# A change to a kernel

A Trainium2 kernel in Tile for eight cores. Each change is traced through the code before it is run; then its result is given, and at the end why.

## The inputs

From the reference program:

~~~python
kernel_name = 'mk_xattn_ffn_d1_seqx_r4_040e11'
~~~

The reference program's inputs, by name, type and shape, before any split over the cores:

~~~text
x: bfloat16 [128, 128, 256]
ctx_1024: bfloat16 [128, 128, 256]
L0_xattn_Wq: bfloat16 [256, 256]
L0_xattn_bq: bfloat16 [256]
L0_xattn_Wk: bfloat16 [256, 256]
L0_xattn_bk: bfloat16 [256]
L0_xattn_Wv: bfloat16 [256, 256]
L0_xattn_bv: bfloat16 [256]
L0_xattn_Wo: bfloat16 [256, 256]
L0_xattn_bo: bfloat16 [256]
L0_ffn_router_w: bfloat16 [32, 256]
L0_ffn_router_b: bfloat16 [32]
L0_ffn_weights1: bfloat16 [32, 256, 64]
L0_ffn_bias1: bfloat16 [32, 64]
L0_ffn_weights2: bfloat16 [32, 64, 256]
L0_ffn_bias2: bfloat16 [32, 256]
~~~

## The kernel

This version passes the check below.

~~~python
import numpy as np
import ml_dtypes
import concourse.bass as bass
import concourse.tile as tile
from concourse import mybir
from concourse.libnrt import PhysicalAddress
from concourse.replica_groups import get_dma_mask_from_physical, logical_to_physical_core_id
BF = mybir.dt.bfloat16
F32 = mybir.dt.float32
I32 = mybir.dt.int32
AF = mybir.ActivationFunctionType
ALU = mybir.AluOpType
AX = mybir.AxisListType
P = 128
T = 16
D = 256
E = 32
G = 4
PHASES = ((0, 12, 128), (12, 16, 64))
XROWS = 8192
ALLC = ("core_a", "core_b", "hbm")
def input_shard_spec():
    return {"x": (ALLC, None, None), "ctx_1024": (ALLC, None, None)}
def _np_bf(a):
    return np.ascontiguousarray(np.asarray(a, dtype=np.float32).astype(ml_dtypes.bfloat16))
def kernel(tc, ins, outs):
    nc = tc.nc
    out = outs[0]
    x, ctx = ins["x"], ins["ctx_1024"]
    ident_d = nc.inline_tensor(_np_bf(np.eye(P)), name="c_ident")
    tri_d = nc.inline_tensor(_np_bf(np.triu(np.ones((P, P)), 1)), name="c_tri")
    par = (np.arange(P) // 16) % 2
    mask_d = nc.inline_tensor(np.stack([par == 0, par == 1], 1).astype(np.float32), name="c_mask")
    sel = np.zeros((P, P), np.float32)
    sel[0] = 1
    sel[64] = 1
    sel_d = nc.inline_tensor(_np_bf(sel), name="c_sel")
    sel64 = np.zeros((P, P), np.float32)
    sel64[0, :64] = 1
    sel64[64, 64:] = 1
    sel64_d = nc.inline_tensor(_np_bf(sel64), name="c_sel64")
    eb = np.stack([np.arange(E) * 128, np.arange(E) * 64])
    ebase_d = nc.inline_tensor(np.tile(eb[None], (P, 1, 1)).astype(np.float32), name="c_ebase")
    with (
        tc.sbuf_pool(name="const", bufs=1) as ap,
        tc.sbuf_pool(name="wk", bufs=2) as wk,
        tc.psum_pool(name="psS", bufs=2) as psS,
        tc.psum_pool(name="psA", bufs=1) as psA,
        tc.psum_pool(name="psM", bufs=3) as psM,
    ):
        xs = [nc.dram_tensor("xs_scratch%d" % k, (XROWS, D), BF) for k in range(2)]
        ys = [nc.dram_tensor("ys_scratch%d" % k, (XROWS, D), BF) for k in range(2)]
        ident = ap.tile([P, P], BF, name="ident")
        tri = ap.tile([P, P], BF, name="tri")
        ones = ap.tile([P, P], BF, name="ones")
        selt = ap.tile([P, P], BF, name="selt")
        selt64 = ap.tile([P, P], BF, name="selt64")
        mask = ap.tile([P, 2], F32, name="mask")
        ebase = ap.tile([P, 2, E], F32, name="ebase")
        w1 = ap.tile([P, E, 2, 64], BF, name="w1")
        w2 = ap.tile([P, 16, D], BF, name="w2")
        b2p = ap.tile([P, 16, D], BF, name="b2p")
        b1t = ap.tile([P, 16], F32, name="b1t")
        b1b = ap.tile([P, 16], BF, name="b1b")
        x2 = ap.tile([P, T, D], BF, name="x2")
        destf = ap.tile([P, T], F32, name="destf")
        desti = ap.tile([P, T], I32, name="desti")
        land = [ap.tile([P, 7, G * D], BF, name="land%d" % g) for g in range(4)]
        x_sb = ap.tile([P, T, D], BF, name="x_sb")
        c_sb = ap.tile([P, T, D], BF, name="c_sb")
        zt = ap.tile([P, 4 * D], BF, name="zt")
        nc.sync.dma_start(ident[:], ident_d[:, :])
        wsb = {}
        for n in ("Wq", "Wk", "Wv", "Wo"):
            wsb[n] = ap.tile([P, 2, D], BF, name="w_" + n)
        def ldw(eng, n):
            eng.dma_start(wsb[n][:], ins["L0_xattn_" + n][:, :].rearrange("(k p) d -> p k d", p=P))
        def ldx(g, n=G):
            s = slice(g * G, g * G + n)
            nc.sync.dma_start(x_sb[:, s, :], x[s, :, :].rearrange("b p d -> p b d"))
        def ldc(g, n=G):
            s = slice(g * G, g * G + n)
            nc.scalar.dma_start(c_sb[:, s, :], ctx[s, :, :].rearrange("b p d -> p b d"))
        ldx(0)
        ldc(0)
        ldw(nc.sync, "Wq")
        ldw(nc.scalar, "Wk")
        ldw(nc.scalar, "Wv")
        rw_sb = ap.tile([E, D], BF, name="rw_sb")
        nc.scalar.dma_start(rw_sb[:], ins["L0_ffn_router_w"][:, :])
        cols = {}
        cbt = ap.tile([P, 4, 2], BF, name="cbt")
        cft = ap.tile([P, 4, 2], F32, name="cft")
        for k, n in enumerate(("bq", "bk", "bv", "bo")):
            nc.gpsimd.dma_start(cbt[:, k, :], ins["L0_xattn_" + n][:].rearrange("(k p) -> p k", p=P))
            cols[n] = cft[:, k, :]
        nc.gpsimd.dma_start(mask[:], mask_d[:, :])
        ldw(nc.sync, "Wo")
        bo_bc = ap.tile([P, D], BF, name="bo_bc")
        nc.sync.dma_start(bo_bc[:], ins["L0_xattn_bo"][:].partition_broadcast(P))
        ldx(1)
        ldc(1)
        ldx(2)
        ldc(2)
        ldx(3)
        ldc(3)
        rb_bc = ap.tile([P, E], BF, name="rb_bc")
        nc.sync.dma_start(rb_bc[:], ins["L0_ffn_router_b"][:].partition_broadcast(P))
        nc.gpsimd.dma_start(tri[:], tri_d[:, :])
        nc.gpsimd.dma_start(ebase[:], ebase_d[:, :, :])
        mh = ap.tile([P, T], F32, name="mh")
        nc.vector.memset(mh[:], -0.5)
        nc.vector.memset(ones[:], 1.0)
        nc.vector.memset(zt[:], 0.0)
        V = ap.tile([P, T, 16, 17], BF, name="V")
        nc.vector.memset(V[:, :, :, 16:17], 1.0)
        nc.gpsimd.memset(b2p[:], 0.0)
        R = ap.tile([P, T + 2, E], BF, name="R")
        nc.vector.memset(R[:], 0.0)
        def late_loads():
            for k, n in ((0, 8), (1, 4)):
                nc.sync.dma_start(
                    xs[k][0 : n * 512, :].rearrange("(q p f) d -> p q (f d)", p=P, f=4),
                    zt[:].unsqueeze(1).to_broadcast([P, n, 4 * D]),
                )
            nc.sync.dma_start(w1[:], ins["L0_ffn_weights1"][:, :, :].rearrange("e (p k) h -> p e k h", k=2))
            for q in range(2):
                nc.sync.dma_start(
                    w2[64 * q : 64 * q + 64, :, :],
                    ins["L0_ffn_weights2"][:, :, :].rearrange("(j q) h d -> q h j d", q=2)[q],
                )
                nc.sync.dma_start(
                    b2p[64 * q : 64 * q + 1, :, :],
                    ins["L0_ffn_bias2"][:, :].rearrange("(j q) d -> q j d", q=2)[q : q + 1],
                )
                nc.sync.dma_start(
                    b1b[64 * q : 64 * q + 64, :],
                    ins["L0_ffn_bias1"][:, :].rearrange("(j q) h -> q h j", q=2)[q],
                )
            nc.sync.dma_start(selt[:], sel_d[:, :])
            nc.sync.dma_start(selt64[:], sel64_d[:, :])
        wqT = ap.tile([P, 2, D], BF, name="wqT")
        wkT = ap.tile([P, 2, D], BF, name="wkT")
        wvT = ap.tile([P, 2, D], BF, name="wvT")
        woR = ap.tile([P, 2, D + E], BF, name="woR")
        rwT = ap.tile([P, 2, 2, E], BF, name="rwT")
        bop = ap.tile([P, D + E], BF, name="bop")
        bof = ap.tile([P, D + E], F32, name="bof")
        sel2 = ap.tile([P, P], BF, name="sel2")
        nc.gpsimd.memset(sel2[:], 0.0)
        nc.gpsimd.memset(sel2[0:1, :], 1.0)
        nc.gpsimd.memset(sel2[32:33, :], 1.0)
        nc.gpsimd.memset(bop[:], 0.0)
        rbf = ap.tile([P, E], F32, name="rbf")
        bqs = ap.tile([P, 2], F32, name="bqs")
        Z = ap.tile([P, T, E], F32, name="Z")
        mv1 = ap.tile([P, T, 2], F32, name="mv1")
        mv2 = ap.tile([P, T, 2], F32, name="mv2")
        rs1 = ap.tile([P, T], F32, name="rs1")
        sd1 = ap.tile([P, T], F32, name="sd1")
        nm1 = ap.tile([P, T], F32, name="nm1")
        rs2 = ap.tile([P, T], F32, name="rs2")
        sd2 = ap.tile([P, T], F32, name="sd2")
        nm2 = ap.tile([P, T], F32, name="nm2")
        M = ap.tile([P, T, E], BF, name="M")
        def mm(shape, dt):
            return psM.tile(shape, dt, name="mm")
        gb = [dict() for _ in range(4)]
        def ln1_stats(t):
            st = wk.tile([P, 6], F32, name="st")
            nc.vector.bn_stats(st[:], x_sb[:, t, :])
            nc.vector.bn_aggr(mv1[:, t, :], st[:])
        def ln1_a(g):
            ts = slice(g * G, g * G + G)
            ve = wk.tile([P, G], F32, name="ve1")
            nc.vector.tensor_scalar(ve[:], mv1[:, ts, 1], 1e-5, None, ALU.add)
            nc.gpsimd.tensor_tensor(rs1[:, ts], ve[:], mh[:, 0:G], ALU.pow)
        def ln1_b(g):
            ts = slice(g * G, g * G + G)
            eng = nc.vector if g < 2 else nc.gpsimd
            gb[g]["xn"] = wk.tile([P, G, D], BF, name="xn")
            for i in range(G):
                t = g * G + i
                eng.tensor_scalar(gb[g]["xn"][:, i, :], x_sb[:, t, :], mv1[:, t, 0:1], rs1[:, t : t + 1], ALU.subtract, ALU.mult)
        def ln1_c(g):
            ts = slice(g * G, g * G + G)
            nc.vector.scalar_tensor_tensor(sd1[:, ts], mv1[:, ts, 1], 1e-5, rs1[:, ts], ALU.add, ALU.mult)
        def tr(g, nm):
            src = gb[g]["xn"][:] if nm == "xnT" else c_sb[:, g * G : g * G + G, :]
            pt = mm([P, 2, G, P], BF)
            for dk in range(2):
                for i in range(G):
                    nc.tensor.transpose(pt[:, dk, i, :], src[:, i, dk * P : dk * P + P], ident[:])
            d = wk.tile([P, 2, G * P], BF, name=nm)
            nc.vector.tensor_copy(d[:], pt[:].rearrange("p k a b -> p k (a b)"))
            gb[g][nm] = d
        def qk(g, p):
            b = gb[g]
            if p == 0:
                b["qT"] = wk.tile([P, 2, 512], BF, name="qT")
                b["kT"] = [wk.tile([P, 2, 512], BF, name="kT%d" % q) for q in range(2)]
            pk = mm([P, 512], F32)
            for dk in range(2):
                nc.tensor.matmul(pk[:], wkT[:, dk, p * P : p * P + P], b["cT"][:, dk, :], start=dk == 0, stop=dk == 1)
            kk = wk.tile([P, 512], BF, name="kk")
            nc.scalar.activation(kk[:], pk[:], AF.Identity, bias=cols["bk"][:, p : p + 1])
            pq = mm([P, 512], F32)
            for dk in range(2):
                nc.tensor.matmul(pq[:], wqT[:, dk, p * P : p * P + P], b["xnT"][:, dk, :], start=dk == 0, stop=dk == 1)
            nc.scalar.activation(b["qT"][:, p, :], pq[:], AF.Identity, bias=bqs[:, p : p + 1])
            for q in range(2):
                nc.vector.tensor_scalar(b["kT"][q][:, p, :], kk[:], mask[:, q : q + 1], None, ALU.mult)
        def vz(g, a0):
            b = gb[g]
            pv = mm([P, 2, D], F32)
            for a in range(2):
                i = a0 * 2 + a
                for dk in range(2):
                    nc.tensor.matmul(pv[:, a, :], b["cT"][:, dk, i * P : i * P + P], wvT[:, dk, :], start=dk == 0, stop=dk == 1)
            t = g * G + a0 * 2
            nc.scalar.copy(V[:, t : t + 2, :, 0:16], pv[:].rearrange("p a (h e) -> p a h e", e=16))
        def zz(g):
            b = gb[g]
            ts = slice(g * G, g * G + G)
            pa = mm([P, G, E], F32)
            for i in range(G):
                for dk in range(2):
                    for hl in range(2):
                        nc.tensor.matmul(pa[:, i, :], b["xnT"][:, dk, i * P : i * P + P], rwT[:, dk, hl, :], start=dk + hl == 0, stop=dk + hl == 2)
            nc.vector.tensor_tensor(Z[:, ts, :], pa[:], sd1[:, ts].unsqueeze(2).to_broadcast([P, G, E]), ALU.mult)
        PTs = {}
        def scores(t, rr):
            g, i = divmod(t, G)
            b = gb[g]
            tk = slice(i * P, i * P + P)
            if rr == 0:
                PTs[t] = wk.tile([P, 4, 512], BF, name="PT", bufs=3)
            ps = psS.tile([P, 2, 512], F32, name="S")
            for pp in range(2):
                for q in range(2):
                    for r2 in range(2):
                        r = rr * 2 + r2
                        nc.tensor.matmul(
                            ps[:, r2, (pp * 2 + q) * P : (pp * 2 + q) * P + P],
                            b["kT"][q][32 * r : 32 * r + 32, pp, tk],
                            b["qT"][32 * r : 32 * r + 32, pp, tk],
                            start=True, stop=True, tile_position=(32 * r, 0),
                        )
            nc.scalar.activation(PTs[t][:, rr * 2 : rr * 2 + 2, :], ps[:], AF.Exp)
        atts = {}
        def avs(t):
            PT = PTs.pop(t)
            av = psA.tile([P, 16, 17], F32, name="av")
            for r in range(4):
                for pp in range(2):
                    for q in range(2):
                        h = 8 * pp + 2 * r + q
                        c0 = (pp * 2 + q) * P
                        nc.tensor.matmul(av[:, h, :], PT[:, r, c0 : c0 + P], V[:, t, h, :], start=True, stop=True)
            rec = wk.tile([P, 16], F32, name="rec")
            nc.vector.reciprocal(rec[:], av[:, :, 16])
            att = wk.tile([P, 16, 16], BF, name="att")
            nc.vector.tensor_tensor(att[:], av[:, :, 0:16], rec[:].unsqueeze(2).to_broadcast([P, 16, 16]), ALU.mult)
            atts[t] = att
        aTs = {}
        def o1(t):
            att = atts.pop(t)
            af = att[:].rearrange("p a b -> p (a b)")
            pt = mm([P, 2, P], BF)
            for dk in range(2):
                nc.tensor.transpose(pt[:, dk, :], af[:, dk * P : dk * P + P], ident[:])
            aT = wk.tile([P, 2, P], BF, name="aT")
            nc.vector.tensor_copy(aT[:], pt[:])
            aTs[t] = aT
        def o2(t):
            aT = aTs.pop(t)
            po = mm([P, D + E], F32)
            nc.tensor.matmul(po[:], sel2[:], bop[:], start=True, stop=False)
            for dk in range(2):
                nc.tensor.matmul(po[:], aT[:, dk, :], woR[:, dk, :], start=False, stop=False)
            nc.tensor.matmul(po[:, 0:D], ident[:], x_sb[:, t, :], start=False, stop=True)
            st2 = wk.tile([P, 6], F32, name="st2")
            nc.vector.bn_stats(st2[:], po[:, 0:D])
            nc.vector.bn_aggr(mv2[:, t, :], st2[:])
            nc.vector.tensor_tensor(Z[:, t, :], po[:, D : D + E], Z[:, t, :], ALU.add)
            nc.scalar.copy(x2[:, t, :], po[:, 0:D])
        def phase_of(g):
            for k, (a, b_, c) in enumerate(PHASES):
                if a <= g * G < b_:
                    return k
        def r1a(g):
            ts = slice(g * G, g * G + G)
            ve = wk.tile([P, G], F32, name="ve2")
            nc.vector.tensor_scalar(ve[:], mv2[:, ts, 1], 1e-5, None, ALU.add)
            nc.gpsimd.tensor_tensor(rs2[:, ts], ve[:], mh[:, 0:G], ALU.pow)
            gb[g]["xn2"] = wk.tile([P, G, D], BF, name="xn2")
            for i in range(G):
                t = g * G + i
                eng = nc.vector if g == 3 and i % 2 else nc.gpsimd
                eng.tensor_scalar(gb[g]["xn2"][:, i, :], x2[:, t, :], mv2[:, t, 0:1], rs2[:, t : t + 1], ALU.subtract, ALU.mult)
        def r1b(g):
            ts = slice(g * G, g * G + G)
            val = wk.tile([P, G, E], F32, name="val")
            nc.vector.tensor_tensor(val[:], Z[:, ts, :], rs2[:, ts].unsqueeze(2).to_broadcast([P, G, E]), ALU.mult)
            nc.vector.tensor_tensor(val[:], val[:], rbf[:].unsqueeze(1).to_broadcast([P, G, E]), ALU.add)
            mx = wk.tile([P, G], F32, name="mx")
            nc.vector.tensor_reduce(mx[:], val[:], AX.X, ALU.max)
            nc.vector.tensor_tensor(M[:, ts, :], val[:], mx[:].unsqueeze(2).to_broadcast([P, G, E]), ALU.is_ge)
        def r2a(g):
            ts = slice(g * G, g * G + G)
            k = phase_of(g)
            first = g * G == PHASES[k][0]
            prk = mm([P, G, E], F32)
            nc.tensor.matmul(prk[:], tri[:], M[:, ts, :], start=True, stop=False)
            for d in range(1, G):
                nc.tensor.matmul(prk[:, d:, :], ones[:], M[:, g * G : g * G + G - d, :], start=False, stop=first and d == G - 1)
            prev = range(PHASES[k][0] // G, g)
            for g0 in prev:
                nc.tensor.matmul(prk[:], ones[:], R[:, g0, :].unsqueeze(1).to_broadcast([P, G, E]), start=False, stop=g0 == prev[-1])
            rk = wk.tile([P, G, E], F32, name="rk")
            nc.vector.tensor_tensor(rk[:], prk[:], ebase[:, k, :].unsqueeze(1).to_broadcast([P, G, E]), ALU.add)
            nc.vector.tensor_tensor(rk[:], rk[:], M[:, ts, :], ALU.mult)
            nc.vector.tensor_reduce(destf[:, ts], rk[:], AX.X, ALU.add)
            nc.vector.tensor_scalar(desti[:, ts], destf[:, ts], 0.0, float(XROWS - 1), ALU.max, ALU.min)
        def r2b(g):
            b = gb[g]
            k = phase_of(g)
            for i in range(G):
                t = g * G + i
                sc = nc.gpsimd.indirect_dma_start(
                    out=xs[k][:, :], out_offset=bass.IndirectOffsetOnAxis(ap=desti[:, t : t + 1], axis=0),
                    in_=b["xn2"][:, i, :], in_offset=None,
                )
                tc.declare_no_dep(sc.ins, group="scat%d" % k, reason="rows are disjoint")
                tc.add_to_no_dep_group("scat%d" % k, sc.ins)
        def r2c(g):
            ts = slice(g * G, g * G + G)
            with nc.allow_low_precision("counts up to 4 are exact"):
                nc.vector.tensor_reduce(R[:, g, :], M[:, ts, :].rearrange("p t e -> p e t"), AX.X, ALU.add)
        mo = {}
        def m_load(k, ch):
            cap = PHASES[k][2]
            base = 0
            rows = slice(base + ch * 512, base + ch * 512 + 512)
            xe = wk.tile([P, 4, D], BF, name="xe", bufs=4)
            nc.sync.dma_start(xe[:], xs[k][rows, :].rearrange("(e s) d -> s e d", s=P))
            mo[k, ch] = [xe, rows]
        def m_tr(k, ch):
            xe = mo[k, ch][0]
            px = mm([P, 4, 2, P], BF)
            xr = xe[:].rearrange("p e (d k) -> p e k d", k=2)
            for e in range(4):
                for kk in range(2):
                    nc.tensor.transpose(px[:, e, kk, :], xr[:, e, kk, :], ident[:])
            xT = wk.tile([P, 4, 2, P], BF, name="xT")
            nc.vector.tensor_copy(xT[:], px[:])
            mo[k, ch][0] = xT
        def m_g1(k, ch):
            xT = mo[k, ch][0]
            if PHASES[k][2] == 128:
                ph = psA.tile([P, 2, P], F32, name="av")
                hs = wk.tile([P, 2, P], BF, name="hs")
                for jj in range(2):
                    for q in range(2):
                        e = 2 * jj + q
                        for kk in range(2):
                            nc.tensor.matmul(
                                ph[64 * q : 64 * q + 64, jj, :], w1[:, ch * 4 + e, kk, :], xT[:, e, kk, :],
                                start=kk == 0, stop=kk == 1, tile_position=(0, 64 * q),
                            )
                for jj in range(2):
                    j = ch * 2 + jj
                    nc.scalar.activation(hs[:, jj, :], ph[:, jj, :], AF.Relu, bias=b1t[:, j : j + 1])
            else:
                ph = psA.tile([P, 4, 64], F32, name="av")
                hs = wk.tile([P, 4, 64], BF, name="hs")
                for jj in range(4):
                    for q in range(2):
                        for kk in range(2):
                            nc.tensor.matmul(
                                ph[64 * q : 64 * q + 64, jj, :], w1[:, ch * 8 + 2 * jj + q, kk, :], xT[:, jj, kk, 64 * q : 64 * q + 64],
                                start=kk == 0, stop=kk == 1, tile_position=(0, 64 * q),
                            )
                for jj in range(4):
                    j = ch * 4 + jj
                    nc.scalar.activation(hs[:, jj, :], ph[:, jj, :], AF.Relu, bias=b1t[:, j : j + 1])
            mo[k, ch][0] = hs
        def m_g2(k, ch):
            hs, rows = mo.pop((k, ch))
            yt = wk.tile([P, 4, D], BF, name="yt")
            if PHASES[k][2] == 128:
                yv = yt[:].rearrange("p (j q) d -> p q j d", q=2)
                pyt = psS.tile([P, 2, 512], F32, name="S")
                pys = [pyt[:, q, :].rearrange("p (a d) -> p a d", d=D) for q in range(2)]
                for jj in range(2):
                    j = ch * 2 + jj
                    for st_ in range(2):
                        for q in range(2):
                            rs = slice(64 * q, 64 * q + 64)
                            lh = hs[rs, jj, :] if st_ == 0 else selt[rs, :]
                            rh = w2 if st_ == 0 else b2p
                            nc.tensor.matmul(pys[q][:, jj, :], lh, rh[rs, j, :], start=st_ == 0, stop=st_ == 1, tile_position=(64 * q, 0))
                nc.scalar.activation(yv[:, 0], pys[0], AF.Relu)
                nc.vector.tensor_scalar(yv[:, 1], pys[1], 0.0, None, ALU.max)
            else:
                pyt = psS.tile([P, 2, 512], F32, name="S")
                for hf in range(2):
                    py = pyt[:, hf, :].rearrange("p (a d) -> p a d", d=D)
                    for jj in range(2):
                        j = ch * 4 + hf * 2 + jj
                        for st_ in range(2):
                            for q in range(2):
                                rs = slice(64 * q, 64 * q + 64)
                                lh = hs[rs, hf * 2 + jj, :] if st_ == 0 else selt64[rs, rs]
                                rh = w2 if st_ == 0 else b2p
                                nc.tensor.matmul(py[rs, jj, :], lh, rh[rs, j, :], start=st_ == 0, stop=st_ == 1, tile_position=(64 * q, 64 * q))
                    if hf == 0:
                        nc.scalar.activation(yt[:, 0:2, :], py, AF.Relu)
                    else:
                        nc.vector.tensor_scalar(yt[:, 2:4, :], py, 0.0, None, ALU.max)
            nc.scalar.dma_start(ys[k][rows, :].rearrange("(e s) d -> s e d", s=P), yt[:])
        def gather(t):
            yg = wk.tile([P, D], BF, name="yg", bufs=4)
            nc.gpsimd.indirect_dma_start(
                out=yg[:], out_offset=None, in_=ys[phase_of(t // G)][:, :],
                in_offset=bass.IndirectOffsetOnAxis(ap=desti[:, t : t + 1], axis=0),
            )
            nc.vector.tensor_tensor(x2[:, t, :], yg[:], x2[:, t, :], ALU.add)
        def store0(g):
            nc.scalar.dma_start(
                out[g * G : g * G + G, :, :].rearrange("b p d -> p b d"), x2[:, g * G : g * G + G, :]
            )
        with tc.collective(replica_groups=[list(range(8))], shared_outs=[l[:] for l in land], sems=4) as cc:
            def send(g):
                for arm in tc.SwitchCoreId([mybir.EngineType.Pool, mybir.EngineType.SP], n=128):
                    r = arm.logical % 8
                    if r == 0:
                        if g == 0:
                            cc.wait_entry_barrier(synchronizes=[l[:] for l in land])
                        nc.sync.dma_start(
                            out[g * G : g * G + G, :, :].rearrange("b p d -> p b d"), x2[:, g * G : g * G + G, :]
                        )
                        cc.wait_inc(cc.sems[g], _expected(arm), acquire=[land[g][:]])
                        for rr in range(1, 8):
                            nc.sync.dma_start(
                                out[rr * T + g * G : rr * T + g * G + G, :, :].rearrange("b p d -> p b d"),
                                land[g][:, rr - 1, :].rearrange("p (b d) -> p b d", d=D),
                            )
                    else:
                        pa, mk = _target(arm)
                        cc.remote_dma(
                            land[g][:, r - 1, :], x2[:, g * G : g * G + G, :].rearrange("p b d -> p (b d)"),
                            remote_sem=cc.sems[g], pid=pa.pnc, routing_id=pa.rid, dma_engine_mask=mk,
                        )
            ctx_m = tc.manual_schedule()
            ctx_m.__enter__()
            for i in range(G):
                ln1_stats(i)
            ln1_a(0)
            def wtr(n, dst, sc):
                pt = mm([P, 2, D], BF)
                for dk in range(2):
                    for ok in range(2):
                        nc.tensor.transpose(pt[:, dk, ok * P : ok * P + P], wsb[n][:, ok, dk * P : dk * P + P], ident[:])
                nc.vector.tensor_scalar(dst, pt[:], sc, None, ALU.mult)
            tr(0, "cT")
            wtr("Wk", wkT[:], 1.0)
            ln1_b(0)
            wtr("Wq", wqT[:], 0.25)
            nc.vector.tensor_copy(cft[:], cbt[:])
            nc.vector.tensor_scalar(bqs[:], cols["bq"], 0.25, None, ALU.mult)
            tr(0, "xnT")
            qk(0, 0)
            qk(0, 1)
            wtr("Wv", wvT[:], 1.0)
            for i in range(G):
                ln1_stats(G + i)
            ln1_a(1)
            vz(0, 0)
            vz(0, 1)
            def prep_o():
                wtr("Wo", woR[:, :, 0:D], 1.0)
                rsum = ap.tile([E, 1], F32, name="rsum")
                nc.vector.tensor_reduce(rsum[:], rw_sb[:], AX.X, ALU.add)
                nc.vector.tensor_scalar(rsum[:], rsum[:], 1.0 / D, None, ALU.mult)
                rwc = ap.tile([E, D], F32, name="rwc")
                nc.vector.tensor_scalar(rwc[:], rw_sb[:], rsum[:], None, ALU.subtract)
                rwh = ap.tile([E, 2, D], BF, name="rwh")
                nc.vector.tensor_copy(rwh[:, 0, :], rwc[:])
                nc.vector.tensor_tensor(rwh[:, 1, :], rwc[:], rwh[:, 0, :], ALU.subtract)
                pt = mm([P, 2, 2, E], BF)
                for dk in range(2):
                    for hl in range(2):
                        nc.tensor.transpose(pt[:, dk, hl, :], rwh[:, hl, dk * P : dk * P + P], ident[0:E, 0:E])
                nc.vector.tensor_copy(rwT[:], pt[:])
                nc.vector.tensor_copy(rbf[:], rb_bc[:])
            def prep_o2():
                pm = mm([P, 2, E], F32)
                for dk in range(2):
                    for ok in range(2):
                        for hl in range(2):
                            nc.tensor.matmul(pm[:, dk, :], wsb["Wo"][:, ok, dk * P : dk * P + P], rwT[:, ok, hl, :], start=ok + hl == 0, stop=ok + hl == 2)
                nc.vector.tensor_copy(woR[:, :, D : D + E], pm[:])
                bvb = ap.tile([P, 2, P], BF, name="bvb")
                bob = ap.tile([P, 2, P], BF, name="bob")
                for k in range(2):
                    nc.vector.tensor_scalar(bvb[:, k, :], ones[:], cols["bv"][:, k : k + 1], None, ALU.mult)
                    nc.vector.tensor_scalar(bob[:, k, :], ones[:], cols["bo"][:, k : k + 1], None, ALU.mult)
                pb = mm([P, D + E], F32)
                for k in range(2):
                    nc.tensor.matmul(pb[:, 0:D], bvb[:, k, :], woR[:, k, 0:D], start=k == 0, stop=k == 1)
                for k in range(2):
                    nc.tensor.matmul(pb[:, D : D + E], bvb[:, k, :], woR[:, k, D : D + E], start=k == 0, stop=False)
                for k in range(2):
                    for hl in range(2):
                        nc.tensor.matmul(pb[:, D : D + E], bob[:, k, :], rwT[:, k, hl, :], start=False, stop=k + hl == 2)
                nc.vector.tensor_tensor(bof[:, 0:D], pb[:, 0:D], bo_bc[:], ALU.add)
                nc.vector.tensor_copy(bof[:, D : D + E], pb[:, D : D + E])
                nc.vector.tensor_copy(bop[0:1, :], bof[0:1, :])
                bl = ap.tile([P, D + E], BF, name="bl")
                nc.vector.tensor_copy(bl[32:33, :], bof[32:33, :])
                nc.vector.tensor_tensor(bop[32:33, :], bof[32:33, :], bl[32:33, :], ALU.subtract)
            F = {t: [] for t in range(T + 16)}
            F[0] += [lambda: ln1_c(0), lambda: ln1_b(1), prep_o]
            F[1] += [prep_o2, lambda: zz(0), late_loads]
            for g in range(3):
                n = g + 1
                F[g * G + 0] += [lambda n=n: ln1_c(n), lambda n=n: tr(n, "cT"), lambda n=n: tr(n, "xnT")]
                F[g * G + 1] += [lambda n=n: qk(n, 0)]
                F[g * G + 2] += [lambda n=n: qk(n, 1)]
                F[g * G + 3] += [lambda n=n: vz(n, 0), lambda n=n: vz(n, 1)]
                F[n * G + 1] += [lambda n=n: zz(n)]
                if g < 2:
                    for i in range(2):
                        F[g * G + i] += [lambda n=n, i=i: ln1_stats((n + 1) * G + 2 * i), lambda n=n, i=i: ln1_stats((n + 1) * G + 2 * i + 1)]
                    F[g * G + 1] += [lambda n=n: ln1_a(n + 1)]
                    F[g * G + 2] += [lambda n=n: ln1_b(n + 1)]
            for g in range(4):
                b = g * G + 6
                F[b] += [lambda g=g: r1a(g)]
                F[b + 1] += [lambda g=g: r1b(g)]
                F[b + 2] += [lambda g=g: r2a(g), lambda g=g: r2b(g), lambda g=g: r2c(g)]
            moeq = []
            def queue_moe(k):
                nch = E * PHASES[k][2] // 512
                for ch in range(nch + 3):
                    for dlt, f in ((3, m_g2), (2, m_g1), (1, m_tr), (0, m_load)):
                        c = ch - dlt
                        if 0 <= c < nch:
                            moeq.append(lambda f=f, k=k, c=c: f(k, c))
            nc.vector.tensor_copy(b1t[:], b1b[:]) if False else None
            for t in range(T + 6):
                if t < T:
                    scores(t, 0)
                if 1 <= t <= T:
                    avs(t - 1)
                if t < T:
                    scores(t, 1)
                if 3 <= t <= T + 2:
                    o2(t - 3)
                if 2 <= t <= T + 1:
                    o1(t - 2)
                for f in F[t]:
                    f()
                if t == 8:
                    nc.vector.tensor_copy(b1t[:], b1b[:])
                if t == T + 2:
                    queue_moe(0)
                    queue_moe(1)
                if t >= T + 2:
                    for _ in range(3):
                        moeq.pop(0)()
            while moeq:
                moeq.pop(0)()
            ctx_m.__exit__(None, None, None)
            for g in range(4):
                for i in range(G):
                    gather(g * G + i)
                send(g)
def _phys(arm, rank):
    base = arm.logical - arm.logical % 8
    return logical_to_physical_core_id(base + rank, arm.node_id_4, trn_type="TRN2")
def _target(arm):
    ph = _phys(arm, 0)
    return PhysicalAddress.from_phys(ph, node_id=arm.node_id_4), get_dma_mask_from_physical(arm.pa.phys, ph)
def _expected(arm):
    me = arm.pa.phys
    return sum(bin(get_dma_mask_from_physical(_phys(arm, rr), me)).count("1") for rr in range(1, 8))
~~~

## The check

Each version is built for the chip and then run in the instruction-level simulator with its race detector on. The run must end, and the outputs must be finite and agree with the reference within bounds. A version can fail by a data race, a semaphore race, a deadlock, NaN or inf, wrong values, a read of memory that it has not written, or a refusal by the build. The simulator fills memory that was never written with NaN and refuses most reads of bytes that still belong to an earlier tile. Tile gives a tile its slot at its first write; tiles of one tag take their slots in the order in which the code first writes them, while other ready work may be reordered; a deadlock over slots is found when the kernel is built.

## Change 1, to the kernel above

~~~diff
--- before.py
+++ after.py
@@ -1,3 +1,4 @@
+import contextlib
 import numpy as np
 import ml_dtypes
 import concourse.bass as bass
@@ -44,10 +45,11 @@
     with (
         tc.sbuf_pool(name="const", bufs=1) as ap,
         tc.sbuf_pool(name="wk", bufs=2) as wk,
-        tc.psum_pool(name="psS", bufs=2) as psS,
-        tc.psum_pool(name="psA", bufs=1) as psA,
-        tc.psum_pool(name="psM", bufs=3) as psM,
+        contextlib.ExitStack() as px_,
     ):
+        psS = px_.enter_context(tc.psum_pool(name="psS", bufs=2))
+        psA = px_.enter_context(tc.psum_pool(name="psA", bufs=1))
+        psM = px_.enter_context(tc.psum_pool(name="psM", bufs=3))
         xs = [nc.dram_tensor("xs_scratch%d" % k, (XROWS, D), BF) for k in range(2)]
         ys = [nc.dram_tensor("ys_scratch%d" % k, (XROWS, D), BF) for k in range(2)]
         ident = ap.tile([P, P], BF, name="ident")
@@ -191,10 +193,10 @@
             for dk in range(2):
                 for i in range(G):
                     nc.tensor.transpose(pt[:, dk, i, :], src[:, i, dk * P : dk * P + P], ident[:])
-            d = wk.tile([P, 2, G * P], BF, name=nm)
+            d = wk.tile([P, 2, G * P], BF, name=nm, bufs=3 if nm == "xnT" else 2)
             nc.vector.tensor_copy(d[:], pt[:].rearrange("p k a b -> p k (a b)"))
             gb[g][nm] = d
-        def qk(g, p):
+        def qk_mm(g, p):
             b = gb[g]
             if p == 0:
                 b["qT"] = wk.tile([P, 2, 512], BF, name="qT")
@@ -202,32 +204,31 @@
             pk = mm([P, 512], F32)
             for dk in range(2):
                 nc.tensor.matmul(pk[:], wkT[:, dk, p * P : p * P + P], b["cT"][:, dk, :], start=dk == 0, stop=dk == 1)
-            kk = wk.tile([P, 512], BF, name="kk")
-            nc.scalar.activation(kk[:], pk[:], AF.Identity, bias=cols["bk"][:, p : p + 1])
             pq = mm([P, 512], F32)
             for dk in range(2):
                 nc.tensor.matmul(pq[:], wqT[:, dk, p * P : p * P + P], b["xnT"][:, dk, :], start=dk == 0, stop=dk == 1)
-            nc.scalar.activation(b["qT"][:, p, :], pq[:], AF.Identity, bias=bqs[:, p : p + 1])
+            b["pk"], b["pq"] = pk, pq
+        def qk_act(g, p):
+            b = gb[g]
+            kk = wk.tile([P, 512], BF, name="kk")
+            nc.scalar.activation(kk[:], b["pk"][:], AF.Identity, bias=cols["bk"][:, p : p + 1])
+            nc.scalar.activation(b["qT"][:, p, :], b["pq"][:], AF.Identity, bias=bqs[:, p : p + 1])
+            b["kk"] = kk
+        def qk_dve(g, p):
+            b = gb[g]
             for q in range(2):
-                nc.vector.tensor_scalar(b["kT"][q][:, p, :], kk[:], mask[:, q : q + 1], None, ALU.mult)
-        def vz(g, a0):
+                nc.vector.tensor_scalar(b["kT"][q][:, p, :], b["kk"][:], mask[:, q : q + 1], None, ALU.mult)
+        def vz_mm(g, a0):
             b = gb[g]
             pv = mm([P, 2, D], F32)
             for a in range(2):
                 i = a0 * 2 + a
                 for dk in range(2):
                     nc.tensor.matmul(pv[:, a, :], b["cT"][:, dk, i * P : i * P + P], wvT[:, dk, :], start=dk == 0, stop=dk == 1)
+            b["pv%d" % a0] = pv
+        def vz_act(g, a0):
             t = g * G + a0 * 2
-            nc.scalar.copy(V[:, t : t + 2, :, 0:16], pv[:].rearrange("p a (h e) -> p a h e", e=16))
-        def zz(g):
-            b = gb[g]
-            ts = slice(g * G, g * G + G)
-            pa = mm([P, G, E], F32)
-            for i in range(G):
-                for dk in range(2):
-                    for hl in range(2):
-                        nc.tensor.matmul(pa[:, i, :], b["xnT"][:, dk, i * P : i * P + P], rwT[:, dk, hl, :], start=dk + hl == 0, stop=dk + hl == 2)
-            nc.vector.tensor_tensor(Z[:, ts, :], pa[:], sd1[:, ts].unsqueeze(2).to_broadcast([P, G, E]), ALU.mult)
+            nc.scalar.copy(V[:, t : t + 2, :, 0:16], gb[g]["pv%d" % a0][:].rearrange("p a (h e) -> p a h e", e=16))
         PTs = {}
         def scores(t, rr):
             g, i = divmod(t, G)
@@ -248,42 +249,60 @@
                         )
             nc.scalar.activation(PTs[t][:, rr * 2 : rr * 2 + 2, :], ps[:], AF.Exp)
         atts = {}
-        def avs(t):
+        avt = {}
+        def av_mm(t):
             PT = PTs.pop(t)
-            av = psA.tile([P, 16, 17], F32, name="av")
+            av = avt[t][0]
             for r in range(4):
                 for pp in range(2):
                     for q in range(2):
                         h = 8 * pp + 2 * r + q
                         c0 = (pp * 2 + q) * P
                         nc.tensor.matmul(av[:, h, :], PT[:, r, c0 : c0 + P], V[:, t, h, :], start=True, stop=True)
+        def av_dve(t):
+            av = avt[t][0]
             rec = wk.tile([P, 16], F32, name="rec")
             nc.vector.reciprocal(rec[:], av[:, :, 16])
             att = wk.tile([P, 16, 16], BF, name="att")
             nc.vector.tensor_tensor(att[:], av[:, :, 0:16], rec[:].unsqueeze(2).to_broadcast([P, 16, 16]), ALU.mult)
             atts[t] = att
         aTs = {}
-        def o1(t):
-            att = atts.pop(t)
-            af = att[:].rearrange("p a b -> p (a b)")
-            pt = mm([P, 2, P], BF)
+        def o1_mm(t, pt):
+            af = atts.pop(t)[:].rearrange("p a b -> p (a b)")
             for dk in range(2):
                 nc.tensor.transpose(pt[:, dk, :], af[:, dk * P : dk * P + P], ident[:])
+        def o1_dve(t, pt):
             aT = wk.tile([P, 2, P], BF, name="aT")
-            nc.vector.tensor_copy(aT[:], pt[:])
+            nc.vector.tensor_copy(aT[:], pt)
             aTs[t] = aT
-        def o2(t):
+        def a_tile(ta, to):
+            bank = psA.tile([P, 512], F32, name="av")
+            if ta is not None:
+                avt[ta] = (bank[:, 0:272].rearrange("p (h e) -> p h e", e=17),)
+            return bank[:, 384:512].bitcast(BF).rearrange("p (k c) -> p k c", c=P)
+        pos = {}
+        def o2_mm(t):
             aT = aTs.pop(t)
-            po = mm([P, D + E], F32)
-            nc.tensor.matmul(po[:], sel2[:], bop[:], start=True, stop=False)
+            g, i = divmod(t, G)
+            po = mm([P, 512], F32)
+            nc.tensor.matmul(po[:, 0 : D + E], sel2[:], bop[:], start=True, stop=False)
             for dk in range(2):
-                nc.tensor.matmul(po[:], aT[:, dk, :], woR[:, dk, :], start=False, stop=False)
+                nc.tensor.matmul(po[:, 0 : D + E], aT[:, dk, :], woR[:, dk, :], start=False, stop=False)
             nc.tensor.matmul(po[:, 0:D], ident[:], x_sb[:, t, :], start=False, stop=True)
+            for dk in range(2):
+                for hl in range(2):
+                    nc.tensor.matmul(po[:, 288:320], gb[g]["xnT"][:, dk, i * P : i * P + P], rwT[:, dk, hl, :], start=dk + hl == 0, stop=dk + hl == 2)
+            pos[t] = po
+        def o2_act(t):
+            nc.scalar.copy(x2[:, t, :], pos[t][:, 0:D])
+        def o2_dve(t):
+            po = pos.pop(t)
+            zt_ = wk.tile([P, E], F32, name="zt_")
+            nc.vector.tensor_copy(zt_[:], po[:, D : D + E])
+            nc.vector.scalar_tensor_tensor(Z[:, t, :], po[:, 288:320], sd1[:, t : t + 1], zt_[:], ALU.mult, ALU.add)
             st2 = wk.tile([P, 6], F32, name="st2")
-            nc.vector.bn_stats(st2[:], po[:, 0:D])
+            nc.vector.bn_stats(st2[:], x2[:, t, :])
             nc.vector.bn_aggr(mv2[:, t, :], st2[:])
-            nc.vector.tensor_tensor(Z[:, t, :], po[:, D : D + E], Z[:, t, :], ALU.add)
-            nc.scalar.copy(x2[:, t, :], po[:, 0:D])
         def phase_of(g):
             for k, (a, b_, c) in enumerate(PHASES):
                 if a <= g * G < b_:
@@ -310,15 +329,21 @@
             ts = slice(g * G, g * G + G)
             k = phase_of(g)
             first = g * G == PHASES[k][0]
-            prk = mm([P, G, E], F32)
-            nc.tensor.matmul(prk[:], tri[:], M[:, ts, :], start=True, stop=False)
+            prt = mm([P, 512], F32)
+            prk = prt[:, 0 : G * E].rearrange("p (a b) -> p a b", b=E)
+            nc.tensor.matmul(prk, tri[:], M[:, ts, :], start=True, stop=False)
             for d in range(1, G):
                 nc.tensor.matmul(prk[:, d:, :], ones[:], M[:, g * G : g * G + G - d, :], start=False, stop=first and d == G - 1)
             prev = range(PHASES[k][0] // G, g)
             for g0 in prev:
-                nc.tensor.matmul(prk[:], ones[:], R[:, g0, :].unsqueeze(1).to_broadcast([P, G, E]), start=False, stop=g0 == prev[-1])
+                nc.tensor.matmul(prk, ones[:], R[:, g0, :].unsqueeze(1).to_broadcast([P, G, E]), start=False, stop=g0 == prev[-1])
+            gb[g]["prk"] = prk
+        def r2d(g):
+            ts = slice(g * G, g * G + G)
+            k = phase_of(g)
+            prk = gb[g]["prk"]
             rk = wk.tile([P, G, E], F32, name="rk")
-            nc.vector.tensor_tensor(rk[:], prk[:], ebase[:, k, :].unsqueeze(1).to_broadcast([P, G, E]), ALU.add)
+            nc.vector.tensor_tensor(rk[:], prk, ebase[:, k, :].unsqueeze(1).to_broadcast([P, G, E]), ALU.add)
             nc.vector.tensor_tensor(rk[:], rk[:], M[:, ts, :], ALU.mult)
             nc.vector.tensor_reduce(destf[:, ts], rk[:], AX.X, ALU.add)
             nc.vector.tensor_scalar(desti[:, ts], destf[:, ts], 0.0, float(XROWS - 1), ALU.max, ALU.min)
@@ -347,7 +372,7 @@
             mo[k, ch] = [xe, rows]
         def m_tr(k, ch):
             xe = mo[k, ch][0]
-            px = mm([P, 4, 2, P], BF)
+            px = psX.tile([P, 4, 2, P], BF, name="px")
             xr = xe[:].rearrange("p e (d k) -> p e k d", k=2)
             for e in range(4):
                 for kk in range(2):
@@ -358,8 +383,8 @@
         def m_g1(k, ch):
             xT = mo[k, ch][0]
             if PHASES[k][2] == 128:
-                ph = psA.tile([P, 2, P], F32, name="av")
-                hs = wk.tile([P, 2, P], BF, name="hs")
+                ph = psH.tile([P, 2, P], F32, name="ph")
+                hs = wk.tile([P, 2, P], BF, name="hs", bufs=3)
                 for jj in range(2):
                     for q in range(2):
                         e = 2 * jj + q
@@ -372,8 +397,8 @@
                     j = ch * 2 + jj
                     nc.scalar.activation(hs[:, jj, :], ph[:, jj, :], AF.Relu, bias=b1t[:, j : j + 1])
             else:
-                ph = psA.tile([P, 4, 64], F32, name="av")
-                hs = wk.tile([P, 4, 64], BF, name="hs")
+                ph = psH.tile([P, 4, 64], F32, name="ph")
+                hs = wk.tile([P, 4, 64], BF, name="hs64", bufs=3)
                 for jj in range(4):
                     for q in range(2):
                         for kk in range(2):
@@ -387,11 +412,9 @@
             mo[k, ch][0] = hs
         def m_g2(k, ch):
             hs, rows = mo.pop((k, ch))
-            yt = wk.tile([P, 4, D], BF, name="yt")
+            yt = [wk.tile([P, 2, D], BF, name="yt%d" % q) for q in range(2)]
+            py = [psY.tile([P, 2, D], F32, name="py") for _ in range(2)]
             if PHASES[k][2] == 128:
-                yv = yt[:].rearrange("p (j q) d -> p q j d", q=2)
-                pyt = psS.tile([P, 2, 512], F32, name="S")
-                pys = [pyt[:, q, :].rearrange("p (a d) -> p a d", d=D) for q in range(2)]
                 for jj in range(2):
                     j = ch * 2 + jj
                     for st_ in range(2):
@@ -399,13 +422,9 @@
                             rs = slice(64 * q, 64 * q + 64)
                             lh = hs[rs, jj, :] if st_ == 0 else selt[rs, :]
                             rh = w2 if st_ == 0 else b2p
-                            nc.tensor.matmul(pys[q][:, jj, :], lh, rh[rs, j, :], start=st_ == 0, stop=st_ == 1, tile_position=(64 * q, 0))
-                nc.scalar.activation(yv[:, 0], pys[0], AF.Relu)
-                nc.vector.tensor_scalar(yv[:, 1], pys[1], 0.0, None, ALU.max)
+                            nc.tensor.matmul(py[q][:, jj, :], lh, rh[rs, j, :], start=st_ == 0, stop=st_ == 1, tile_position=(64 * q, 0))
             else:
-                pyt = psS.tile([P, 2, 512], F32, name="S")
                 for hf in range(2):
-                    py = pyt[:, hf, :].rearrange("p (a d) -> p a d", d=D)
                     for jj in range(2):
                         j = ch * 4 + hf * 2 + jj
                         for st_ in range(2):
@@ -413,12 +432,13 @@
                                 rs = slice(64 * q, 64 * q + 64)
                                 lh = hs[rs, hf * 2 + jj, :] if st_ == 0 else selt64[rs, rs]
                                 rh = w2 if st_ == 0 else b2p
-                                nc.tensor.matmul(py[rs, jj, :], lh, rh[rs, j, :], start=st_ == 0, stop=st_ == 1, tile_position=(64 * q, 64 * q))
-                    if hf == 0:
-                        nc.scalar.activation(yt[:, 0:2, :], py, AF.Relu)
-                    else:
-                        nc.vector.tensor_scalar(yt[:, 2:4, :], py, 0.0, None, ALU.max)
-            nc.scalar.dma_start(ys[k][rows, :].rearrange("(e s) d -> s e d", s=P), yt[:])
+                                nc.tensor.matmul(py[hf][rs, jj, :], lh, rh[rs, j, :], start=st_ == 0, stop=st_ == 1, tile_position=(64 * q, 64 * q))
+            nc.scalar.activation(yt[0][:], py[0][:], AF.Relu)
+            nc.vector.tensor_scalar(yt[1][:], py[1][:], 0.0, None, ALU.max)
+            yd = ys[k][rows, :].rearrange("(e s) d -> s e d", s=P)
+            for q in range(2):
+                sl = slice(q, 4, 2) if PHASES[k][2] == 128 else slice(2 * q, 2 * q + 2)
+                (nc.scalar if q == 0 else nc.sync).dma_start(yd[:, sl, :], yt[q][:])
         def gather(t):
             yg = wk.tile([P, D], BF, name="yg", bufs=4)
             nc.gpsimd.indirect_dma_start(
@@ -470,14 +490,17 @@
             nc.vector.tensor_copy(cft[:], cbt[:])
             nc.vector.tensor_scalar(bqs[:], cols["bq"], 0.25, None, ALU.mult)
             tr(0, "xnT")
-            qk(0, 0)
-            qk(0, 1)
+            qk_mm(0, 0)
+            qk_act(0, 0)
+            qk_dve(0, 0)
+            qk_mm(0, 1)
+            qk_act(0, 1)
+            qk_dve(0, 1)
             wtr("Wv", wvT[:], 1.0)
             for i in range(G):
                 ln1_stats(G + i)
             ln1_a(1)
-            vz(0, 0)
-            vz(0, 1)
+            ln1_b(1)
             def prep_o():
                 wtr("Wo", woR[:, :, 0:D], 1.0)
                 rsum = ap.tile([E, 1], F32, name="rsum")
@@ -520,58 +543,89 @@
                 bl = ap.tile([P, D + E], BF, name="bl")
                 nc.vector.tensor_copy(bl[32:33, :], bof[32:33, :])
                 nc.vector.tensor_tensor(bop[32:33, :], bof[32:33, :], bl[32:33, :], ALU.subtract)
-            F = {t: [] for t in range(T + 16)}
-            F[0] += [lambda: ln1_c(0), lambda: ln1_b(1), prep_o]
-            F[1] += [prep_o2, lambda: zz(0), late_loads]
+            NS = T + 16
+            FP = {t: [] for t in range(-1, NS)}
+            FA = {t: [] for t in range(-1, NS)}
+            FD = {t: [] for t in range(-1, NS)}
+            FQ = {t: [] for t in range(-1, NS)}
+            FP[0] += [lambda: vz_mm(0, 0), lambda: vz_act(0, 0), lambda: vz_mm(0, 1), lambda: vz_act(0, 1)]
+            FD[0] += [lambda: ln1_c(0)]
             for g in range(3):
                 n = g + 1
-                F[g * G + 0] += [lambda n=n: ln1_c(n), lambda n=n: tr(n, "cT"), lambda n=n: tr(n, "xnT")]
-                F[g * G + 1] += [lambda n=n: qk(n, 0)]
-                F[g * G + 2] += [lambda n=n: qk(n, 1)]
-                F[g * G + 3] += [lambda n=n: vz(n, 0), lambda n=n: vz(n, 1)]
-                F[n * G + 1] += [lambda n=n: zz(n)]
-                if g < 2:
-                    for i in range(2):
-                        F[g * G + i] += [lambda n=n, i=i: ln1_stats((n + 1) * G + 2 * i), lambda n=n, i=i: ln1_stats((n + 1) * G + 2 * i + 1)]
-                    F[g * G + 1] += [lambda n=n: ln1_a(n + 1)]
-                    F[g * G + 2] += [lambda n=n: ln1_b(n + 1)]
+                s0 = g * G
+                FP[s0 + 0] += [lambda n=n: tr(n, "cT"), lambda n=n: tr(n, "xnT")]
+                FP[s0 + 1] += [lambda n=n: qk_mm(n, 0)]
+                FA[s0 + 2] += [lambda n=n: qk_act(n, 0)]
+                FD[s0 + 2] += [lambda n=n: qk_dve(n, 0)]
+                FP[s0 + 2] += [lambda n=n: qk_mm(n, 1)]
+                FA[s0 + 3] += [lambda n=n: qk_act(n, 1)]
+                FD[s0 + 3] += [lambda n=n: qk_dve(n, 1)]
+                FP[s0 + 3] += [lambda n=n: vz_mm(n, 0), lambda n=n: vz_mm(n, 1)]
+                FA[s0 + 4] += [lambda n=n: vz_act(n, 0), lambda n=n: vz_act(n, 1)]
+                FD[s0 + 1] += [lambda n=n: ln1_c(n)]
+            for i in range(4):
+                FD[i // 2].append(lambda i=i: ln1_stats(8 + i))
+                FD[2 + i].append(lambda i=i: ln1_stats(12 + i))
+            FD[1].append(lambda: ln1_a(2))
+            FQ[2].append(lambda: ln1_b(2))
+            FD[5].append(lambda: ln1_a(3))
+            FQ[6].append(lambda: ln1_b(3))
+            FP[0].append(prep_o)
+            FP[1].insert(0, prep_o2)
+            FD[1].append(late_loads)
+            FD[8].append(lambda: nc.vector.tensor_copy(b1t[:], b1b[:]))
             for g in range(4):
-                b = g * G + 6
-                F[b] += [lambda g=g: r1a(g)]
-                F[b + 1] += [lambda g=g: r1b(g)]
-                F[b + 2] += [lambda g=g: r2a(g), lambda g=g: r2b(g), lambda g=g: r2c(g)]
-            moeq = []
-            def queue_moe(k):
-                nch = E * PHASES[k][2] // 512
-                for ch in range(nch + 3):
-                    for dlt, f in ((3, m_g2), (2, m_g1), (1, m_tr), (0, m_load)):
-                        c = ch - dlt
-                        if 0 <= c < nch:
-                            moeq.append(lambda f=f, k=k, c=c: f(k, c))
-            nc.vector.tensor_copy(b1t[:], b1b[:]) if False else None
+                b = g * G + 7
+                FD[b].append(lambda g=g: r1a(g))
+                FD[b + 1].append(lambda g=g: r1b(g))
+                FP[b + 1].append(lambda g=g: r2a(g))
+                FD[b + 2] += [lambda g=g: r2d(g), lambda g=g: r2c(g)]
+                FQ[b + 2].append(lambda g=g: r2b(g))
             for t in range(T + 6):
                 if t < T:
                     scores(t, 0)
-                if 1 <= t <= T:
-                    avs(t - 1)
+                for f in FA[t]:
+                    f()
+                ta = t - 1 if 1 <= t <= T else None
+                to = t - 2 if 2 <= t <= T + 1 else None
+                if ta is not None or to is not None:
+                    pt = a_tile(ta, to)
+                if ta is not None:
+                    av_mm(ta)
+                if to is not None:
+                    o1_mm(to, pt)
                 if t < T:
                     scores(t, 1)
+                if ta is not None:
+                    av_dve(ta)
+                if to is not None:
+                    o1_dve(to, pt)
+                if 4 <= t <= T + 3:
+                    o2_dve(t - 4)
                 if 3 <= t <= T + 2:
-                    o2(t - 3)
-                if 2 <= t <= T + 1:
-                    o1(t - 2)
-                for f in F[t]:
+                    o2_mm(t - 3)
+                    o2_act(t - 3)
+                for f in FP[t]:
                     f()
-                if t == 8:
-                    nc.vector.tensor_copy(b1t[:], b1b[:])
-                if t == T + 2:
-                    queue_moe(0)
-                    queue_moe(1)
-                if t >= T + 2:
-                    for _ in range(3):
-                        moeq.pop(0)()
-            while moeq:
-                moeq.pop(0)()
+                for f in FD[t]:
+                    f()
+                for f in FQ[t]:
+                    f()
+            px_.close()
+            psX = px_.enter_context(tc.psum_pool(name="psX", bufs=2))
+            psH = px_.enter_context(tc.psum_pool(name="psH", bufs=2))
+            psY = px_.enter_context(tc.psum_pool(name="psY", bufs=4))
+            seq = [(0, c) for c in range(8)] + [(1, c) for c in range(4)]
+            n = len(seq)
+            for c in range(n + 4):
+                if c < n:
+                    m_load(*seq[c])
+                if 1 <= c <= n:
+                    m_tr(*seq[c - 1])
+                if 2 <= c <= n + 1:
+                    m_g1(*seq[c - 2])
+                if 4 <= c <= n + 3:
+                    m_g2(*seq[c - 4])
             ctx_m.__exit__(None, None, None)
             for g in range(4):
                 for i in range(G):
~~~

### Trace

1. Hunks in order.
- Import and pools: psS, psA and psM move into the ExitStack `px_`.
- `tr`: xnT gets bufs=3.
- `qk` and `vz` are split into mm/act/dve parts. `zz` is removed.
- `avs`, `o1` and `o2` are split. `a_tile` puts av and the transpose output in one psA bank. `po` becomes a full bank with router columns 288:320. Z is now written by `o2_dve`, and bn_stats reads x2.
- `r2a` is split: `r2a` keeps the matmuls and `r2d` takes the vector part.
- MoE: px, ph and py move to psX, psH and psY. hs gets bufs=3. yt becomes two tiles stored from two queues.
- Prologue: qk parts in sequence, with `ln1_b(1)` moved there.
- Schedule: lists FP, FA, FD and FQ, with a new trip order. Then `px_.close()`, three new pools and an explicit MoE loop.

2. PSUM space. In the first phase S is 2 × 2 banks, av 1 and mm 3, which makes 8. In the second phase psX is 2 × [4,2,128] bf16 = 2048 bytes = 1 bank each, psH 2 and psY 4, which makes 8. `px_.close()` comes before the new `enter_context` calls, and `m_tr`, `m_g1` and `m_g2` run only after psX, psH and psY are bound. This fits.

3. Shared bank in `a_tile`. av takes fp32 columns 0:272 (16 × 17). The transpose output takes 384:512, which is 128 words or 256 bf16, viewed as [2,128]. The columns are disjoint. Does a start flag there spoil a sum? Each av matmul has `start=True, stop=True`, so nothing accumulates across instructions. The Trainium skill's PSUM page says `first_mm` clears bits, not data, so finished columns keep their values. The transposes are unit-step with even runs, so each element lands at its own address. Closed.

4. Bank of `po`. Columns 0:288 accumulate through sel2, two woR matmuls and ident. Only afterwards does the 288:320 group begin with `start=dk + hl == 0`, which clears the bank's bits once the first group is complete. Its remaining three matmuls add to bits that its first one set. `scalar_tensor_tensor` has one PSUM tensor, `po[:, 288:320]`, while `zt_` is in SBUF, so the one-PSUM-input rule holds. Closed.

5. Attention order. For g=1: cT and xnT are made in trip 0, after the prologue's `ln1_b(1)`. `qk_mm(1,0)` is in trip 1 and `qk_act(1,0)` in FA[2]. `b["pk"]` is replaced only in FP[2], later in that trip. `qk_dve(1,0)` is in FD[2], before `b["kk"]` changes in FA[3]. `scores(4,0)` in trip 4 finds both halves of kT written. `vz_act(1,·)` in FA[4] precedes `av_mm(4)` in trip 5. xnT(0) is last read by `o2_mm(3)` in trip 6, and xnT(3) is first written in trip 8, so three slots suffice.

6. LN1 statistics. `ln1_stats(8..11)` are in FD[0] and FD[1], `ln1_a(2)` is appended to FD[1] after them, and `ln1_b(2)` is in FQ[2]. Stats 12..15 are in FD[2..5], with `ln1_a(3)` after stats(15) in FD[5]. `ln1_c(1)` in FD[1] precedes `o2_dve(4)` in trip 8. Closed.

7. mm slots, three of them. In trip 3 po(0), pv0 and pv1 are live: 3. In trip 5 po(2), pk and pq: 3. In trip 9 prt of group 0 is live from trip 8, then come po(6), pk and pq: 4. Does pq wait for ever? It needs prt released by `r2d(0)` in FD[9]. `r2d(0)` is vector work that depends on earlier matmuls and on no later TensorE instruction. Before it on VectorE in that trip stand `av_dve`, `o1_dve`, `o2_dve` and `ln1_c(3)`, none needing pq. There is no cycle in the data. How `manual_schedule` treats such a late release is not printed, so this is a residual risk only.

8. Routing order. The schedule writes, with `b = g * G + 7`:
`FD[b].append(lambda g=g: r1a(g))`
`FD[b + 1].append(lambda g=g: r1b(g))`
`FP[b + 1].append(lambda g=g: r2a(g))`
`FD[b + 2] += [lambda g=g: r2d(g), lambda g=g: r2c(g)]`.
The upstream side is sound: `o2_dve(3)` runs in trip 7 before FD[7], so mv2 and Z for group 0 are complete at `r1a(0)` and `r1b(0)`.

9. Does `r2a(0)` follow `r1b(0)`? Both are keyed to trip 8. The trip body runs `for f in FP[t]`, then `for f in FD[t]`, then FQ. So `r2a(0)` is traced first. Its first matmul is `nc.tensor.matmul(prk, tri[:], M[:, ts, :], start=True, stop=False)` with ts = 0:4, and the three `ones` matmuls read M[:, 0:3], M[:, 0:2] and M[:, 0:1].

10. Who writes M[:, 0:4] earlier? M is `ap.tile([P, T, E], BF, name="M")` with no memset; the memsets cover R, V's ones column, b2p, zt, sel2, bop, mh and ones. The only writer is `r1b`: `nc.vector.tensor_tensor(M[:, ts, :], val[:], mx[:]..., ALU.is_ge)`, reached in FD[8]. Since dependencies follow the traced order, the matmul is a read with no earlier write, and `r1b(0)` is merely held behind it as a later write. No semaphore can make the read wait for the new mask.

11. Could an earlier trip write M? `r1b(0)` is called once, in trip 8. The old lists had r1b at `F[b + 1]` and r2a at `F[b + 2]`, a whole trip apart. The new keys put them in one trip, in the wrong order. The same happens in trip 12 for g=1, 16 for g=2 and 20 for g=3. M is not even first written, and so has no slot by Tile's rule, when `r2a(0)` reads it.

12. Consequence if the read were allowed: NaN in M goes through TensorE into prk, rk and destf. The unwritten read itself comes before that.

13. Remaining places. `r2c(g)` in FD[b+2] reads M after r1b, and `r2a(g+1)` four trips later reads R after it. `r2b(g)` in FQ[b+2] follows `r2d`. The last key is 12 + 9 = 21, inside range(22).

14. MoE. yt pieces: for cap 128, `slice(q, 4, 2)` matches experts 2jj+q. For cap 64, slots 2q and 2q+1 match hf=q. hs is written at c-2 and read at c-4, so three tiles are live, which bufs=3 covers with m_g1 emitted before m_g2. b1t is copied in FD[8]. Closed.

15. Ranking. The read of never-written M by `r2a(0)` in trip 8 is certain on every schedule. The slot pressure of trip 9 comes later and has no cycle. The forecast is a refused read of unwritten memory, with NaN as the next most likely form.

Verdict before the run: it reads memory that it has not written, or goes out of bounds (chance of passing: 3 in 100).

### Result

The version read memory that it had not written, or went out of bounds.

~~~text
concourse.bass_interp.WorkerFailure: Worker process crashed during simulation: 1 (exit code 1), 2 (exit code 1), 3 (exit code 1), 4 (exit code 1), 5 (exit code 1), 6 (exit code 1), 7 (exit code 1), 8 (exit code 1)
Worker 1 raised RuntimeError: Attempt to read data for sbuf tensor M_195 (id: 56) accessed memory that's uninitialized
(The other workers' errors are in this exception's `raised`, and on stderr.)
~~~

## Trying a fix

Steps 9 to 11 of the trace found this fault. The message's sbuf tensor M_195 is the tile M, and the uninitialized bytes are the mask M[:, 0:4, :] that r2a(0) reads in trip 8 before r1b(0) writes it; workers 1 to 8 all crash.

~~~diff
--- before.py
+++ after.py
@@ -578,7 +578,6 @@
                 b = g * G + 7
                 FD[b].append(lambda g=g: r1a(g))
-                FD[b + 1].append(lambda g=g: r1b(g))
-                FP[b + 1].append(lambda g=g: r2a(g))
-                FD[b + 2] += [lambda g=g: r2d(g), lambda g=g: r2c(g)]
+                FD[b + 1] += [lambda g=g: r1b(g), lambda g=g: r2a(g), lambda g=g: r2d(g)]
+                FD[b + 2].append(lambda g=g: r2c(g))
                 FQ[b + 2].append(lambda g=g: r2b(g))
             for t in range(T + 6):
~~~

M is now written before r2a in trips 8, 12, 16 and 20. Calling r2d straight after releases prt before trip 9, where po(6), pk and pq fill all three mm slots; r2a in FP[9] would instead need a fourth slot, freed only behind it. R, desti and the scatters keep their order. What remains is later code that this failure hid: the reopened PSUM pools, the split stores, and routing with statistics from the rounded x2. Chance of passing: 82 in 100.

The patched version passed the check.

The run confirms that M is written before every `r2a`, and that the reopened PSUM pools and the split stores pass the check. The patched version was not run on a chip. The patch cures the fault. It gives up the trip that the change left between `r2a` and `r2d`: in trips 8, 12, 16 and 20 the mask, the rank matmuls and the vector part now follow one another. No other place needs mending.

## Why change 1 failed

Tile takes dependencies from the order in which the code is traced, so a matmul traced ahead of the only write of its operand has no producer to wait for. The rule comes from the code order and the message. In the earlier passing kernel the same read was safe because `r1b` stood in `F[b + 1]` and `r2a` in `F[b + 2]`. A chip would be harmed (not run): the ranks, and so `desti`, would come from whatever bytes lay in `M`.

The trace in hindsight. The forecast before the first run was right. Steps 9 and 10 decided it; step 11 gave the trips 8, 12, 16 and 20, which recount correctly.

One false count, in step 13: "`r2a(g+1)` four trips later reads R after it". From `r2c(g)` in `FD[b + 2]` to `r2a(g+1)` at `b + 5` is three trips (9 to 12 for g=0); the order it argues still holds.

Step 7 left open how `manual_schedule` treats the fourth `mm` tile of trip 9. The failing version reached simulation, so the build found no slot deadlock there. In the patched version `r2d(0)` releases `prt` in trip 8, so the fourth tile does not arise. Its pass bears out the later steps on routing and MoE, which the first run did not reach.

To carry over. When one schedule list is split into several that run in a fixed order inside each trip, check for every producer and consumer that share a trip key that the producer's list runs first, and that the consumed tile has an earlier write.
